# A change to a kernel

A Trainium2 kernel in raw Bass. Each change is traced through the code before it is run; then its result is given, and at the end why.

## The inputs

From the reference program:

~~~python
kernel_name = 'mk_xattn_ffn_d1_seqx_r8_7d802f'
~~~

The reference program's inputs, by name, type and shape:

~~~text
x: float32 [8, 56, 128]
ctx_768: float32 [8, 1500, 96]
L0_xattn_Wq: float32 [128, 512]
L0_xattn_Wk: float32 [96, 512]
L0_xattn_Wv: float32 [96, 512]
L0_xattn_Wout: float32 [512, 128]
L0_xattn_bout: float32 [128]
L0_ffn_clip_x: float32 [1]
L0_ffn_clip_down: float32 [1]
L0_ffn_w_gate: float32 [352, 128]
L0_ffn_w_up: float32 [352, 128]
L0_ffn_w_down: float32 [128, 352]
~~~

## The kernel

This version passes the check below. Parts that the changes do not touch are left out, as marked.

~~~python
import concourse.bass as bass
from concourse import mybir
from contextlib import ExitStack
F32 = mybir.dt.float32
F32R = mybir.dt.float32r
BF16 = mybir.dt.bfloat16
ACT = mybir.ActivationFunctionType
ALU = mybir.AluOpType
AX = mybir.AxisListType
B, S, D = 8, 56, 128
M, C = 1500, 96
H, DH = 8, 64
F = 352
KT = 125
T = M // KT
HQ = H * S
G = 4
GQ = HQ // G
MC = 500
NM = M // MC
CHUNKS = G * NM
PAIRS = B // 2
TOK = 2 * S
ALLTOK = B * S
LAG = 3
NATIVE = (2, 5, 8, 11)
SPLIT = tuple(t for t in range(T) if t not in NATIVE)
# ... lines 28 to 35 stand in the diff
QMAX = 127.0
ROUND = 1.5 * 2.0 ** 23
HALVES = [slice(0, ALLTOK // 2), slice(ALLTOK // 2, ALLTOK)]
FT = [(0, 128), (128, 128), (256, 96)]
def chunks_at(b, t):
# ... lines 41 to 44 left out
    if b == 0:
        return [(1, c) for c in range(sum(FIRST_CHUNK_PLAN[:t]), sum(FIRST_CHUNK_PLAN[:t + 1]))]
# ... lines 47 to 54 stand in the diff
            return stack.enter_context(nc.sbuf_tensor(name, shape, dt))
        def ps(name, cols=512, dt=F32):
            return stack.enter_context(nc.psum_tensor(name, [128, cols], dt))
        def sem(name):
# ... lines 59 to 70 stand in the diff
        stats = sb("stats", [TOK, PAIRS, 6])
        mv = sb("mv", [TOK, PAIRS, 2])
        rstd = sb("rstd", [TOK, PAIRS])
        veps = sb("veps", [TOK, PAIRS])
        nt = sb("nt", [TOK, PAIRS])
        minus_half = sb("minus_half", [TOK, PAIRS])
        xn = sb("xn", [TOK, PAIRS, D])
        xnT = sb("xnT", [D, ALLTOK])
# ... lines 79 to 83 left out
        q_hi = sb("q_hi", [C + 1, B, HQ], F32R)
        q_lo = sb("q_lo", [C, B, HQ], F32R)
        ctxT_in = [sb(f"ctxT_in{p}", [C, M]) for p in range(2)]
        ctxT_hi = [sb(f"ctxT_hi{p}", [C + 1, M], F32R) for p in range(3)]
        ctxT_lo = [sb(f"ctxT_lo{p}", [C, M], F32R) for p in range(2)]
        ctx_in = [sb(f"ctx_in{p}", [KT, NS, C]) for p in range(2)]
        ctx_hi = [sb(f"ctx_hi{p}", [KT, NS, D], F32R) for p in range(2)]
        ctx_lo = [sb(f"ctx_lo{p}", [KT, NS, C], F32R) for p in range(2)]
        ctx_nat = [sb(f"ctx_nat{p}", [KT, NN, D]) for p in range(2)]
        chunk_max = sb("chunk_max", [GQ, G, NM])
        maxima = [sb(f"maxima{p}", [GQ, G]) for p in range(2)]
        e_full = sb("e_full", [KT, RING, HQ])
# ... lines 96 to 100 left out
        attn = sb("attn", [C, H, 2, S])
# ... lines 102 to 124 left out
        ht1, ht2 = sb("ht1", [128, 3, ALLTOK]), sb("ht2", [128, 3, ALLTOK], BF16)
        hq = sb("hq", [128, 3, ALLTOK], BF16)
        x1T, y = sb("x1T", [D, ALLTOK]), sb("y", [D, ALLTOK])
# ... lines 128 to 148 stand in the diff
            xhT_made x1T_made x1T_copied xmax3_step xmax_step xmax_spread xscale_made x_raised x_quantised
            gate_made up_made up2_made silu_made h_made last_h_made h_step hmax_ready hmax_spread hs_made
# ... lines 151 to 156 stand in the diff
        norm_half = [sem(f"norm_half{k}") for k in range(2)]
        max_moved = [sem(f"max_moved{p}") for p in range(2)]
        block = stack.enter_context(nc.Block())
# ... lines 160 to 167 stand in the diff
            if b == 0:
# ... lines 169 to 174 stand in the diff
                sp.dma_start(ctxT_in[b % 2][:, :], ctxT_d[b, :, :]).then_inc(ctxT_loaded[b % 2], 16)
            def load_ctx(b):
                sp.dma_start(ctx_in[b % 2][:, :, :].rearrange("k t c -> k (t c)"), ctx_d[b, :, 0:NS * C])\
                    .then_inc(ctx_loaded[b % 2], 16)
            def load_nat(b):
# ... lines 180 to 197 stand in the diff
            sp.dma_start(wu[0:96, 2, :], wu_d[256:F, :]).then_inc(s.ffn_loaded, 16)
            sp.dma_start(wd[:, :], wd_d).then_inc(s.ffn_loaded, 16)
            wait_ctxT_lo(sp, 0)
            load_ctxT(2)
            sp.wait_ge(s.ctx_lo_made, 2)
# ... lines 203 to 219 left out
        def _(pool):
            pool.memset(ident[:, :], 0.0).then_inc(s.ident_made, 1)
            pool.wait_ge(s.ident_made, 1)
            pool.memset(minus_half[:, :], -0.5).then_inc(s.consts_made, 1)
            pool.wait_ge(s.consts_made, 1)
# ... lines 225 to 256 stand in the diff
                                   q_hi[0:C, 1:B, h * S:(h + 1) * S], ALU.subtract).then_inc(s.q_lo_made, 1)
            for n in range(T * B):
                b, t = divmod(n, T)
                if t in SPLIT:
                    k = n % RING
# ... lines 262 to 267 stand in the diff
                        .then_inc(s.pow2_made, 1)
            pool.wait_ge(s.veps2_made, PAIRS)
            pool.tensor_tensor(rstd2[:, :], veps2[:, :], minus_half[:, 0:1], ALU.pow).then_inc(s.pow2_made, 1)
            pool.wait_ge(s.silu_made, 3)
            pool.wait_ge(s.up2_made, 1)
            for cols in HALVES:
                pool.tensor_tensor(hh[0:96, 2, cols], silu[0:96, 2, cols], up2[:, cols], ALU.mult)\
                    .then_inc(s.last_h_made, 1)
        @block.scalar
# ... lines 277 to 325 stand in the diff
                    .then_inc(s.ctxT_hi_made, 1)
            def split_ctx_hi(b, k):
                if k == 0:
                    act.wait_ge(ctx_loaded[b % 2], 16 * (b // 2 + 1))
                    if b >= 2:
                        act.wait_ge(s.pv_done, T * (b - 1))
                tiles = slice(k * HALF_S, (k + 1) * HALF_S)
                act.activation(ctx_hi[b % 2][:, tiles, 0:C], ctx_in[b % 2][:, tiles, :], ACT.Copy)\
                    .then_inc(s.ctx_hi_made, 1)
# ... lines 335 to 346 stand in the diff
                if t in SPLIT:
                    act.activation(e_hi[:, k, :], p_s[n % 2][0:KT, 0:HQ], ACT.Exp, scale=SCALE)\
# ... lines 349 to 378 left out
            for f, (f0, fn) in enumerate(FT):
                act.wait_ge(s.gate_made, f + 1)
                act.activation(silu[0:fn, f, :], g_banks[f][0:fn, 0:ALLTOK], ACT.Silu,
                               scale=xscale[0:fn, f:f + 1]).then_inc(s.silu_made, 1)
# ... lines 383 to 391 left out
        def _(dve):
            dve.memset(filler[:, :], 0.0).then_inc(s.filler_made, 1)
            dve.memset(warm[:, :], 0.0).then_inc(s.warm_made, 1)
            dve.memset(hmax[:, :], 0.0)
# ... lines 396 to 421 stand in the diff
                    dve.wait_ge(s.scored, T * (b - 1))
                dve.tensor_tensor(ctxT_lo[b % 2][:, key_piece(k)], ctxT_in[b % 2][:, key_piece(k)],
                                  ctxT_hi[b % 3][0:C, key_piece(k)], ALU.subtract).then_inc(s.ctxT_lo_made, 1)
            def split_ctx_lo(b, k):
                if b == 0:
                    dve.wait_ge(s.first_ctx_hi_made, 1)
                else:
                    dve.wait_ge(s.ctx_hi_made, 2 * (b - 1) + k + 1)
                if k == 0 and b >= 2:
                    dve.wait_ge(s.pv_done, T * (b - 1))
                tiles = slice(k * HALF_S, (k + 1) * HALF_S)
                dve.tensor_tensor(ctx_lo[b % 2][:, tiles, :], ctx_in[b % 2][:, tiles, :], ctx_hi[b % 2][:, tiles, 0:C],
                                  ALU.subtract).then_inc(s.ctx_lo_made, 1)
            def chunk(b, c):
                dve.wait_ge(s.max_scored, CHUNKS * b + c + 1)
# ... lines 437 to 458 stand in the diff
                    dve.wait_ge(s.pv_done, T * b + T)
                    dve.transpose(den_t[:, :], p_o[par][C:128, 0:HQ]).then_inc(s.norm_step, 1)
                elif step == 1:
                    dve.wait_ge(s.norm_step, done + 1)
# ... lines 463 to 477 left out
            def normalise_last():
# ... lines 479 to 492 left out
                def rows(k, cols, blocks, heads):
# ... lines 494 to 496 left out
                def scale(k, cols, blocks, heads):
# ... lines 498 to 510 left out
                rows(*halves[1])
                scale(*halves[1])
# ... lines 513 to 518 stand in the diff
                elif step == 1:
                    dve.wait_ge(s.x1_made, p + 1)
                    dve.bn_stats(stats2[:, :], x1_now[:, :]).then_inc(s.ln2_step, 1)
# ... lines 522 to 538 left out
            def quantise_weights():
# ... lines 540 to 559 left out
                for n, (w, q, r, cols) in enumerate(jobs):
                    dve.wait_ge(s.w_step2, 1 + n)
                    dve.tensor_scalar(q, wt2[0:w.shape[0], cols], -QMAX - 1, None, ALU.max)\
# ... lines 563 to 584 stand in the diff
                        split_ctx_lo(b + 1, (t - 5) // 2)
                    if b % 2 == 0 and b and t >= T - 3:
                        for step in ((0,), (1,), (2, 3))[t - (T - 3)]:
# ... lines 588 to 644 left out
            for k, cols in enumerate(HALVES):
                dve.wait_ge(s.last_h_made, k + 1)
                last = largest(2 + k, 2, cols)
# ... lines 648 to 674 left out
            for k, cols in enumerate(HALVES):
                dve.wait_ge(s.y_made, k + 1)
                dve.scalar_tensor_tensor(y[:, cols], y_banks[k][:, 0:ALLTOK // 2], hs[:, 0:1], x1T[:, cols],
                                         ALU.mult, ALU.add).then_inc(s.y_step, 1)
        @block.tensor
        def _(pe):
            def busy(n, bank):
                for _ in range(n):
# ... lines 683 to 709 stand in the diff
                b, t = divmod(n, T)
                if t == 0:
# ... lines 712 to 717 stand in the diff
                o = p_s[n % 2][0:KT, 0:HQ]
                pe.matmul(o, ctxT_lo[b % 2][:, keys], q_hi[0:C, b, :], start=True, stop=False)
                pe.matmul(o, ctxT_hi[b % 3][0:C, keys], q_lo[:, b, :], start=False, stop=False)
                if t == 0:
                    pe.wait_ge(max_moved[b % 2], 16 * G * (b // 2 + 1))
                pe.matmul(o, ctxT_hi[b % 3][:, keys], q_hi[:, b, :], start=False, stop=True).then_inc(s.scored, 1)
            def weighted(n):
# ... lines 725 to 734 stand in the diff
                        pe.wait_ge(nat_loaded[b % 2], 16 * (b // 2 + 1))
# ... lines 736 to 747 left out
                pe.wait_ge(s.lo_made, splits_before(n) + 1)
                pe.matmul(o[:, 0:HQ], ctx_hi[b % 2][:, j, :], e_lo[:, k, :], start=False, stop=(t == T - 1),
                          skip_group_check=True).then_inc(s.pv_done, 1)
# ... lines 751 to 773 stand in the diff
                for f, (f0, fn) in enumerate(FT):
                    if k < 2:
                        last = pe.transpose(o[:, f0:f0 + fn], (wg_q, wu_q)[k][0:fn, f, :], ident16[0:fn, 0:fn])
                    else:
# ... lines 778 to 833 stand in the diff
                weighted(n)
# ... lines 835 to 871 left out
            for f, (f0, fn) in enumerate(FT):
                pe.wait_ge(s.h_quantised, f + 1)
                for k, cols in enumerate(HALVES):
                    last = pe.matmul(y_banks[k][:, 0:ALLTOK // 2], wdT[0:fn, f, :], hq[0:fn, f, cols],
# ... lines 876 to 878 left out
def newton(dve, r, t, v, step, n):
    dve.tensor_tensor(t, r, r, ALU.mult).then_inc(step, 1)
    dve.wait_ge(step, n + 1)
    dve.tensor_tensor(t, t, v, ALU.mult).then_inc(step, 1)
    dve.wait_ge(step, n + 2)
    dve.scalar_tensor_tensor(r, t, 3.0, r, ALU.subtract, ALU.mult).then_inc(step, 1)
    dve.wait_ge(step, n + 3)
def kernel(x, ctx_768, L0_xattn_Wq, L0_xattn_Wk, L0_xattn_Wv, L0_xattn_Wout, L0_xattn_bout,
# ... lines 887 to 892 left out
    arrays = {
# ... lines 894 to 906 stand in the diff
    nc = bacc.Bacc("TRN2", target_bir_lowering=False, num_devices=1)
    args = [nc.dram_tensor(k, v.shape, mybir.dt.from_np(v.dtype), kind="ExternalInput").ap() for k, v in arrays.items()]
    out = nc.dram_tensor("out_d", (D, ALLTOK), F32, kind="ExternalOutput").ap()
# ... lines 910 to 913 left out
~~~

## The check

Each version is built for the chip and then run in the instruction-level simulator with its race detector on. The run must end, and the outputs must be finite and agree with the reference within bounds. A version can fail by a data race, a semaphore race, a deadlock, NaN or inf, wrong values, a read of memory that it has not written, or a refusal by the build. The simulator fills memory that was never written with NaN and refuses most reads of bytes that still belong to an earlier tile.

## Change 1, to the kernel above

~~~diff
--- before.py
+++ after.py
@@ -28,8 +28,8 @@
 NS, NN = len(SPLIT), len(NATIVE)
 HALF_S = NS // 2
 FIRST_CHUNK_PLAN = (0, 1, 1, 1, 1, 1, 1, 2, 2, 2)
-FIRST_QUERY_PLAN = (1, 2, 2, 3)
-DVE_HEADS = 2
+FULL_HEADS = 3
+HP = H // 2
 RING = 4
 SCALE = DH ** -0.5
 EPS = 1e-5
@@ -47,8 +47,7 @@
     return [(b + 1, t + 2)]
 def splits_before(n):
     return NS * (n // T) + sum(t < n % T for t in SPLIT)
-def program(nc, x_d, ctxT_d, ctx_d, wqT_d, wkT_d, wvT_d, wout_d, bout_d, clipx_d, clipd_d,
-            wg_d, wu_d, wd_d, out_d):
+def program(nc, x_d, ctxT_d, ctx_d, wqT_d, wkT_d, wvT_d, wout_d, misc_d, wg_d, wu_d, wd_d, out_d):
     stack = ExitStack()
     with stack:
         def sb(name, shape, dt=F32):
@@ -59,12 +58,11 @@
             return stack.enter_context(nc.semaphore(name))
         ident = sb("ident", [128, 128])
         ident16 = sb("ident16", [128, 128], BF16)
-        wqT, wkT = sb("wqT", [DH, H, D]), sb("wkT", [DH, H, C])
-        wvT, wout = sb("wvT", [DH, H, C]), sb("wout", [DH, H, D])
-        wqk = sb("wqk", [D, H, C])
-        wvo = sb("wvo", [C, H, D])
-        bout = sb("bout", [TOK, D])
-        clips = sb("clips", [128, 2])
+        wqT, wkT = sb("wqT", [2 * DH, HP, D]), sb("wkT", [2 * DH, HP, C])
+        wvT, wout = sb("wvT", [2 * DH, HP, C]), sb("wout", [2 * DH, HP, D])
+        wqk = sb("wqk", [D, 2, HP, C])
+        wvo = sb("wvo", [C, 2, HP, D])
+        misc = sb("misc", [128, D + 2])
         sig127 = sb("sig127", [128, 2])
         x_in = sb("x_in", [TOK, PAIRS, D])
         xb = sb("xb", [TOK, PAIRS, D])
@@ -128,21 +126,24 @@
         warm = sb("warm", [1, 2])
         filler = sb("filler", [128, 1], BF16)
         q_full = [buf[0:C, j, S:ALLTOK] for buf in (silu, hh, ht1) for j in range(3)]
-        p_s = [ps(f"p_s{i}") for i in range(2)]
+        p_sw = ps("p_sw", 2 * 512)
         p_m = ps("p_m", NM * 512)
-        p_o = [ps(f"p_o{i}") for i in range(2)]
-        p_x = ps("p_x")
+        p_n = ps("p_n", NM * 512)
+        p_s = [p_sw[:, 512 * i:512 * i + 512] for i in range(2)]
         p_mb = [p_m[:, 512 * i:512 * i + 512] for i in range(NM)]
-        q_banks = [p_s[0], p_s[1], p_o[0], p_o[1]]
+        p_nb = [p_n[:, 512 * i:512 * i + 512] for i in range(NM)]
+        p_o, p_x = p_nb[0:2], p_nb[2]
+        q_banks = [p_s[0], p_s[1], p_s[0], p_s[1], p_mb[0], p_mb[1], p_x, p_o[1]]
+        first_q = [p_s[0][0:C, 384:496], p_s[1][0:C, 384:496], p_s[0][0:C, 0:GQ], p_s[0][0:C, GQ:2 * GQ]]
         g_banks = [p_s[0], p_s[1], p_x]
         u_banks = p_mb
         xh_banks = [p_o[0], p_s[1]]
         y_banks = [p_o[0], p_o[1]]
         names = """
-            x_loaded qk_loaded vo_loaded bias_loaded ffn_loaded filler_made warm_made ident_made consts_made ones_made
-            ln_step pow_made xn_made xnT_made xnT_copied wqk_made wqk_copied wvo_made wvo_copied clip_exp clip_step
-            first_q_made first_q_hi_made first_q_full_made first_ctxT_hi_made first_ctxT_lo_made first_ctx_hi_made first_q_lo_made q_made q_hi_made q_full_made q_lo_made
-            last_q_lo_made row_made ctxT_hi_made ctxT_lo_made ctx_hi_made ctx_lo_made
+            x0_loaded x_loaded vo_loaded misc_loaded ffn_loaded filler_made warm_made ident_made consts_made ones_made
+            ln_step ln0_step pow_made xn_made xnT_made xnT_copied wqk_made wqk_copied wvo_made wvo_copied clip_exp clip_step
+            first_q_made first_q_hi_made first_q_full_made ctxT0_hi_made ctxT0_rest_made ctxT1_hi_made first_ctxT_lo_made first_ctx_hi_made
+            first_q_lo_made first_max_made xb_made q_made q_hi_made q_full_made q_lo_made last_q_lo_made row_made ctxT_hi_made ctxT_lo_made ctx_hi_made ctx_lo_made
             max_scored chunk_max_made max_made scored exp_made lo_made pv_done norm_step attn_made last_attn_made
             projected x1_made x1_kept ln2_step veps2_made pow2_made x_centred xh_made
             w_step w_step2 w_quantised wT_made wT_copied
@@ -151,6 +152,8 @@
             h_step2 h_raised h_quantised y_made y_step out_stored""".split()
         sems = {n: sem(n) for n in names}
         s = type("Sems", (), sems)
+        qk_loaded = [sem(f"qk_loaded{k}") for k in range(2)]
+        first_ctxT_loaded = [sem(f"first_ctxT_loaded{k}") for k in range(NM)]
         ctxT_loaded = [sem(f"ctxT_loaded{p}") for p in range(2)]
         ctx_loaded = [sem(f"ctx_loaded{p}") for p in range(2)]
         nat_loaded = [sem(f"nat_loaded{p}") for p in range(2)]
@@ -160,8 +163,12 @@
         def key_piece(k):
             return slice(k * MC, (k + 1) * MC)
         def wait_ctxT_hi(eng, b, k):
-            if b < 2:
-                eng.wait_ge(s.first_ctxT_hi_made, b + 1)
+            if b == 0 and k == 0:
+                eng.wait_ge(s.ctxT0_hi_made, 1)
+            elif b == 0:
+                eng.wait_ge(s.ctxT0_rest_made, k)
+            elif b == 1:
+                eng.wait_ge(s.ctxT1_hi_made, k + 1)
             else:
                 eng.wait_ge(s.ctxT_hi_made, NM * (b - 2) + k + 1)
         def wait_ctxT_lo(eng, b):
@@ -169,6 +176,11 @@
                 eng.wait_ge(s.first_ctxT_lo_made, 1)
             else:
                 eng.wait_ge(s.ctxT_lo_made, NM * b)
+        def wait_ctxT_in(eng, b):
+            if b % 2:
+                eng.wait_ge(ctxT_loaded[1], 16 * (b // 2 + 1))
+            else:
+                eng.wait_ge(ctxT_loaded[0], 16 * (b // 2))
         @block.sync
         def _(sp):
             def load_ctxT(b):
@@ -180,18 +192,22 @@
                 sp.dma_start(ctx_nat[b % 2][:, :, 0:C],
                              ctx_d[b, :, NS * C:T * C].rearrange("k (t c) -> k t c", c=C)).then_inc(nat_loaded[b % 2], 16)
             def move_max(b, g):
-                sp.wait_ge(s.max_made, G * b + g + 1)
+                sp.wait_ge(s.max_made, G * (b - 1) + g + 1)
                 sp.dma_start(q_hi[C:C + 1, b, g * GQ:(g + 1) * GQ].bitcast(F32),
                              maxima[b % 2][:, g:g + 1]).then_inc(max_moved[b % 2], 16)
-            sp.dma_start(x_in[:, :, :], x_d).then_inc(s.x_loaded, 16)
-            sp.dma_start(wqT[:, :, :], wqT_d).then_inc(s.qk_loaded, 16)
-            load_ctxT(0)
-            sp.wait_ge(s.qk_loaded, 32)
-            load_ctxT(1)
+            sp.dma_start(x_in[:, 0, :], x_d[:, 0, :]).then_inc(s.x0_loaded, 16)
+            sp.dma_start(wqT[:, 0:2, :], wqT_d[:, 0:2, :]).then_inc(qk_loaded[0], 16)
+            sp.dma_start(x_in[:, 1:PAIRS, :], x_d[:, 1:PAIRS, :]).then_inc(s.x_loaded, 16)
+            for k in range(NM):
+                sp.dma_start(ctxT_in[0][:, key_piece(k)], ctxT_d[0, :, key_piece(k)]).then_inc(first_ctxT_loaded[k], 16)
             load_ctx(0)
             load_nat(0)
+            load_ctxT(1)
             load_ctx(1)
             load_nat(1)
+            sp.dma_start(wvT[:, :, :], wvT_d).then_inc(s.vo_loaded, 16)
+            sp.dma_start(wout[:, :, :], wout_d).then_inc(s.vo_loaded, 16)
+            sp.dma_start(misc[:, :], misc_d).then_inc(s.misc_loaded, 16)
             sp.dma_start(wg[:, 0:2, :], wg_d[0:256, :].rearrange("(t p) h -> p t h", p=128)).then_inc(s.ffn_loaded, 16)
             sp.dma_start(wg[0:96, 2, :], wg_d[256:F, :]).then_inc(s.ffn_loaded, 16)
             sp.dma_start(wu[:, 0:2, :], wu_d[0:256, :].rearrange("(t p) h -> p t h", p=128)).then_inc(s.ffn_loaded, 16)
@@ -225,32 +241,34 @@
             pool.affine_select(out=ident[:, :], in_=ident[:, :], compare_op=ALU.not_equal, fill=1.0,
                                base=0, pattern=[[-1, 128]], channel_multiplier=1).then_inc(s.ident_made, 1)
             pool.wait_ge(s.ident_made, 2)
-            pool.tensor_copy(ident16[:, :], ident[:, :]).then_inc(s.ident_made, 1)
-            pool.wait_ge(s.ident_made, 3)
             pool.memset(ctxT_hi[0][C:C + 1, :].bitcast(F32), -1.0).then_inc(s.ones_made, 1)
             pool.wait_ge(s.ones_made, 1)
+            pool.wait_ge(s.ln0_step, 3)
+            pool.tensor_tensor(rstd[:, 0:1], veps[:, 0:1], minus_half[:, 0:1], ALU.pow).then_inc(s.pow_made, 1)
+            pool.wait_ge(s.pow_made, 1)
             pool.memset(ctx_hi[0][:, :, C:D].bitcast(F32), 1.0).then_inc(s.ones_made, 1)
             pool.wait_ge(s.ones_made, 2)
+            pool.wait_ge(s.ln_step, 3)
+            pool.tensor_tensor(rstd[:, 1:PAIRS], veps[:, 1:PAIRS], minus_half[:, 1:PAIRS], ALU.pow)\
+                .then_inc(s.pow_made, 1)
+            pool.wait_ge(s.pow_made, 2)
             pool.memset(ctx_nat[0][:, :, C:D], 1.0).then_inc(s.ones_made, 1)
             pool.wait_ge(s.ones_made, 3)
-            pool.wait_ge(s.ln_step, 3)
-            pool.tensor_tensor(rstd[:, :], veps[:, :], minus_half[:, :], ALU.pow).then_inc(s.pow_made, 1)
-            pool.wait_ge(s.pow_made, 1)
-            pool.memset(ctxT_hi[1][C:C + 1, :].bitcast(F32), -1.0).then_inc(s.ones_made, 1)
-            pool.wait_ge(s.ones_made, 4)
-            pool.memset(ctx_hi[1][:, :, C:D].bitcast(F32), 1.0).then_inc(s.ones_made, 1)
-            pool.wait_ge(s.ones_made, 5)
-            pool.memset(ctx_nat[1][:, :, C:D], 1.0).then_inc(s.ones_made, 1)
-            pool.wait_ge(s.ones_made, 6)
-            pool.memset(ctxT_hi[2][C:C + 1, :].bitcast(F32), -1.0).then_inc(s.ones_made, 1)
-            pool.wait_ge(s.ones_made, 7)
-            wait_ctxT_hi(pool, 0, 0)
+            for k in range(1, NM):
+                pool.wait_ge(first_ctxT_loaded[k], 16)
+                pool.tensor_copy(ctxT_hi[0][0:C, key_piece(k)], ctxT_in[0][:, key_piece(k)]).then_inc(s.ctxT0_rest_made, 1)
+                pool.wait_ge(s.ctxT0_rest_made, k)
+            pool.wait_ge(s.ctxT0_hi_made, 1)
             pool.tensor_tensor(ctxT_lo[0][:, :], ctxT_in[0][:, :], ctxT_hi[0][0:C, :], ALU.subtract)\
                 .then_inc(s.first_ctxT_lo_made, 1)
             pool.wait_ge(s.first_q_full_made, G)
             pool.tensor_tensor(q_lo[:, 0, :], e_full[0:C, 0, :], q_hi[0:C, 0, :], ALU.subtract)\
                 .then_inc(s.first_q_lo_made, 1)
-            for h in range(H - DVE_HEADS):
+            pool.wait_ge(ctx_loaded[0], 16)
+            pool.tensor_copy(ctx_hi[0][:, :, 0:C], ctx_in[0][:, :, :]).then_inc(s.first_ctx_hi_made, 1)
+            pool.memset(ctxT_hi[1][C:C + 1, :].bitcast(F32), -1.0).then_inc(s.ones_made, 1)
+            pool.wait_ge(s.ones_made, 4)
+            for h in range(FULL_HEADS):
                 pool.wait_ge(s.q_full_made, h + 1)
                 pool.tensor_tensor(q_lo[:, 1:B, h * S:(h + 1) * S],
                                    q_full[h].rearrange("p (b i) -> p b i", i=S),
@@ -262,6 +280,20 @@
                     pool.wait_ge(s.exp_made, 2 * n + 2)
                     pool.tensor_tensor(e_lo[:, k, :], e_full[:, k, :], e_hi[:, k, :], ALU.subtract)\
                         .then_inc(s.lo_made, 1)
+                if n == 4:
+                    pool.memset(ctx_hi[1][:, :, C:D].bitcast(F32), 1.0).then_inc(s.ones_made, 1)
+                    pool.wait_ge(s.ones_made, 5)
+                    pool.memset(ctx_nat[1][:, :, C:D], 1.0).then_inc(s.ones_made, 1)
+                    pool.wait_ge(s.ones_made, 6)
+                if n == 7:
+                    pool.memset(ctxT_hi[2][C:C + 1, :].bitcast(F32), -1.0).then_inc(s.ones_made, 1)
+                if n == T + 2:
+                    pool.wait_ge(s.misc_loaded, 16)
+                    pool.tensor_tensor(xb[:, :, :], x_in[:, :, :],
+                                       misc[0:TOK, 0:D].unsqueeze(1).to_broadcast([TOK, PAIRS, D]), ALU.add)\
+                        .then_inc(s.xb_made, 1)
+                if n == T + 5:
+                    pool.tensor_copy(ident16[:, :], ident[:, :]).then_inc(s.ident_made, 1)
                 if b % 2 and b >= 3 and t == 1:
                     pool.wait_ge(s.veps2_made, (b - 1) // 2)
                     pool.tensor_tensor(rstd2[:, :], veps2[:, :], minus_half[:, 0:1], ALU.pow)\
@@ -277,49 +309,46 @@
         def _(act):
             act.wait_ge(s.warm_made, 1)
             act.activation(warm[:, :], warm[:, :], ACT.Exp)
-            act.dma_start(wkT[:, :, :], wkT_d).then_inc(s.qk_loaded, 16)
-            act.dma_start(clips[:, 0:1], clipx_d).then_inc(s.bias_loaded, 16)
-            act.dma_start(clips[:, 1:2], clipd_d).then_inc(s.bias_loaded, 16)
-            act.dma_start(bout[:, :], bout_d).then_inc(s.bias_loaded, 16)
-            act.dma_start(wvT[:, :, :], wvT_d).then_inc(s.vo_loaded, 16)
-            act.dma_start(wout[:, :, :], wout_d).then_inc(s.vo_loaded, 16)
+            act.dma_start(wkT[:, 0:2, :], wkT_d[:, 0:2, :]).then_inc(qk_loaded[0], 16)
+            act.dma_start(wkT[:, 2:HP, :], wkT_d[:, 2:HP, :]).then_inc(qk_loaded[1], 16)
+            act.dma_start(wqT[:, 2:HP, :], wqT_d[:, 2:HP, :]).then_inc(qk_loaded[1], 16)
             for k in range(2):
                 act.wait_ge(s.wqk_made, k + 1)
-                act.activation(wqk[:, 4 * k:4 * k + 4, :],
-                               p_mb[k][:, 0:4 * C].rearrange("p (h c) -> p h c", c=C), ACT.Copy)\
+                act.activation(wqk[:, :, 2 * k:2 * k + 2, :].rearrange("d k j c -> d k (j c)"),
+                               p_sw[:, :].rearrange("d (k c) -> d k c", k=2)[:, :, 2 * k * C:(2 * k + 2) * C], ACT.Copy)\
                     .then_inc(s.wqk_copied, 1)
                 if k == 0:
                     act.wait_ge(s.xnT_made, 1)
                     act.activation(xnT[:, 0:TOK], p_mb[2][:, 0:TOK], ACT.Copy, scale=-0.5).then_inc(s.xnT_copied, 1)
             for g in range(G):
                 act.wait_ge(s.first_q_made, g + 1)
-                act.activation(q_hi[0:C, 0, g * GQ:(g + 1) * GQ], q_banks[g][0:C, 0:GQ], ACT.Copy)\
-                    .then_inc(s.first_q_hi_made, 1)
+                act.activation(q_hi[0:C, 0, g * GQ:(g + 1) * GQ], first_q[g], ACT.Copy).then_inc(s.first_q_hi_made, 1)
+            for g in range(G):
+                act.activation(e_full[0:C, 0, g * GQ:(g + 1) * GQ], first_q[g], ACT.Copy)\
+                    .then_inc(s.first_q_full_made, 1)
             act.wait_ge(s.xnT_made, 2)
-            act.activation(xnT[:, TOK:ALLTOK], p_x[:, TOK:ALLTOK], ACT.Copy, scale=-0.5).then_inc(s.xnT_copied, 1)
-            for g in range(G):
-                act.activation(e_full[0:C, 0, g * GQ:(g + 1) * GQ], q_banks[g][0:C, 0:GQ], ACT.Copy)\
-                    .then_inc(s.first_q_full_made, 1)
-            act.wait_ge(s.bias_loaded, 48)
-            act.activation(sig127[:, :], clips[:, :], ACT.Exp, scale=-1.0).then_inc(s.clip_exp, 1)
+            act.activation(xnT[:, TOK:ALLTOK], p_s[1][:, 0:ALLTOK - TOK], ACT.Copy, scale=-0.5).then_inc(s.xnT_copied, 1)
             def row_copy(k, cols):
                 act.wait_ge(s.row_made, k + 1)
-                act.activation(q_hi[C:C + 1, 0, cols], p_x[C:C + 1, cols], ACT.Copy)\
+                act.activation(q_hi[C:C + 1, 0, cols], p_mb[2][C:C + 1, cols], ACT.Copy)\
                     .then_inc(max_moved[0], 8 * G)
-            for h in range(H):
-                q_psum = q_banks[h % 4][0:C, S:ALLTOK]
-                if h == H - DVE_HEADS - 1:
-                    row_copy(0, slice(0, 3 * GQ))
-                if h == H - DVE_HEADS:
-                    row_copy(1, slice(3 * GQ, HQ))
+            def split_q(h):
+                q_psum = q_banks[h][0:C, S:ALLTOK]
                 act.wait_ge(s.q_made, h + 1)
                 act.activation(q_hi[0:C, 1:B, h * S:(h + 1) * S], q_psum.rearrange("p (b i) -> p b i", i=S), ACT.Copy)\
                     .then_inc(s.q_hi_made, 1)
-                if h < H - DVE_HEADS:
+                if h < FULL_HEADS:
                     act.activation(q_full[h], q_psum, ACT.Copy).then_inc(s.q_full_made, 1)
+            for h in range(3):
+                split_q(h)
+            row_copy(0, slice(0, 3 * GQ))
+            split_q(3)
+            row_copy(1, slice(3 * GQ, HQ))
+            split_q(4)
+            split_q(5)
             def split_ctxT_hi(b, k):
                 if k == 0:
-                    act.wait_ge(ctxT_loaded[b % 2], 16 * (b // 2 + 1))
+                    wait_ctxT_in(act, b)
                     if b >= 3:
                         act.wait_ge(s.scored, T * (b - 2))
                 act.activation(ctxT_hi[b % 3][0:C, key_piece(k)], ctxT_in[b % 2][:, key_piece(k)], ACT.Copy)\
@@ -335,12 +364,16 @@
             for n in range(T * B):
                 b, t = divmod(n, T)
                 k = n % RING
-                if b == 0 and t in (2, 6):
-                    part = t // 4
-                    act.wait_ge(s.wvo_made, part + 1)
-                    act.activation(wvo[:, 4 * part:4 * part + 4, :],
-                                   p_x[0:C, 0:4 * D].rearrange("p (h c) -> p h c", c=D), ACT.Copy)\
-                        .then_inc(s.wvo_copied, 1)
+                if b == 0 and t in (1, 2):
+                    split_q(5 + t)
+                if b == 1 and t == T - 1:
+                    act.wait_ge(s.wvo_made, 1)
+                    for k, bank in enumerate((p_o[0], p_x)):
+                        act.activation(wvo[:, k, :, :], bank[0:C, 0:HP * D].rearrange("p (j c) -> p j c", c=D), ACT.Copy)\
+                            .then_inc(s.wvo_copied, 1)
+                if b == 1 and t == 2:
+                    act.wait_ge(s.misc_loaded, 16)
+                    act.activation(sig127[:, :], misc[:, D:D + 2], ACT.Exp, scale=-1.0).then_inc(s.clip_exp, 1)
                 act.wait_ge(s.scored, n + 1)
                 if n >= RING:
                     act.wait_ge(s.pv_done, n - RING + 1)
@@ -396,26 +429,55 @@
             dve.memset(rounding[:, 0:1], ROUND)
             dve.memset(rounding[:, 1:2], QMAX + 1 - ROUND)
             dve.memset(wmax[:, :], 1.0).then_inc(s.w_step, 1)
+            dve.wait_ge(s.x0_loaded, 16)
+            dve.bn_stats(stats[:, 0, :], x_in[:, 0, :]).then_inc(s.ln0_step, 1)
+            dve.wait_ge(s.ln0_step, 1)
+            dve.bn_aggr(mv[:, 0, :], stats[:, 0, :]).then_inc(s.ln0_step, 1)
+            dve.wait_ge(s.ln0_step, 2)
+            dve.tensor_scalar(veps[:, 0:1], mv[:, 0, 1:2], EPS, None, ALU.add).then_inc(s.ln0_step, 1)
             dve.wait_ge(s.x_loaded, 16)
-            for p in range(PAIRS):
+            for p in range(1, PAIRS):
                 last = dve.bn_stats(stats[:, p, :], x_in[:, p, :])
             last.then_inc(s.ln_step, 1)
+            dve.wait_ge(s.ln0_step, 3)
+            dve.wait_ge(s.pow_made, 1)
+            dve.scalar_tensor_tensor(nt[:, 0:1], rstd[:, 0:1], rstd[:, 0:1], veps[:, 0:1], ALU.mult, ALU.mult)\
+                .then_inc(s.ln0_step, 1)
+            dve.wait_ge(s.ln0_step, 4)
+            dve.scalar_tensor_tensor(rstd[:, 0:1], nt[:, 0:1], 3.0, rstd[:, 0:1], ALU.subtract, ALU.mult)\
+                .then_inc(s.ln0_step, 1)
+            dve.wait_ge(s.ln0_step, 5)
+            def centre(p):
+                dve.tensor_scalar(xn[:, p, :], x_in[:, p, :], mv[:, p, 0:1], rstd[:, p:p + 1],
+                                  ALU.subtract, ALU.mult).then_inc(s.xn_made, 1)
+            centre(0)
             dve.wait_ge(s.ln_step, 1)
-            for p in range(PAIRS):
+            for p in range(1, PAIRS):
                 last = dve.bn_aggr(mv[:, p, :], stats[:, p, :])
             last.then_inc(s.ln_step, 1)
             dve.wait_ge(s.ln_step, 2)
-            dve.tensor_scalar(veps[:, :], mv[:, :, 1], EPS, None, ALU.add).then_inc(s.ln_step, 1)
+            dve.tensor_scalar(veps[:, 1:PAIRS], mv[:, 1:PAIRS, 1], EPS, None, ALU.add).then_inc(s.ln_step, 1)
+            dve.wait_ge(first_ctxT_loaded[0], 16)
+            dve.tensor_copy(ctxT_hi[0][0:C, key_piece(0)], ctxT_in[0][:, key_piece(0)]).then_inc(s.ctxT0_hi_made, 1)
             dve.wait_ge(s.ln_step, 3)
-            dve.wait_ge(s.pow_made, 1)
-            newton(dve, rstd[:, :], nt[:, :], veps[:, :], s.ln_step, 3)
-            for p in range(PAIRS):
-                dve.tensor_scalar(xn[:, p, :], x_in[:, p, :], mv[:, p, 0:1], rstd[:, p:p + 1],
-                                  ALU.subtract, ALU.mult).then_inc(s.xn_made, 1)
-            def first_ctxT_hi(b):
-                dve.wait_ge(ctxT_loaded[b], 16)
-                dve.tensor_copy(ctxT_hi[b][0:C, :], ctxT_in[b][:, :]).then_inc(s.first_ctxT_hi_made, 1)
-            first_ctxT_hi(0)
+            dve.wait_ge(s.pow_made, 2)
+            newton(dve, rstd[:, 1:PAIRS], nt[:, 1:PAIRS], veps[:, 1:PAIRS], s.ln_step, 3)
+            for p in range(1, PAIRS):
+                centre(p)
+            def ctxT1_hi(k):
+                if k == 0:
+                    dve.wait_ge(ctxT_loaded[1], 16)
+                dve.tensor_copy(ctxT_hi[1][0:C, key_piece(k)], ctxT_in[1][:, key_piece(k)]).then_inc(s.ctxT1_hi_made, 1)
+            def first_max(g):
+                dve.wait_ge(s.max_scored, NM * (g + 1))
+                banks = (p_m, p_n)[g % 2][0:GQ, :].rearrange("p (k c) -> p k c", k=NM)
+                dve.reduce_max(maxima[0][:, g:g + 1], banks[:, :, 0:MC], AX.XY).then_inc(s.first_max_made, 1)
+            def split_q_lo(h):
+                dve.wait_ge(s.q_hi_made, h + 1)
+                heads_q = slice(h * S, (h + 1) * S)
+                dve.tensor_tensor(q_lo[:, 1:B, heads_q],
+                                  q_banks[h][0:C, S:ALLTOK].rearrange("p (b i) -> p b i", i=S),
+                                  q_hi[0:C, 1:B, heads_q], ALU.subtract).then_inc(s.last_q_lo_made, 1)
             def split_ctxT_lo(b, k):
                 wait_ctxT_hi(dve, b, k)
                 if k == 0 and b >= 2:
@@ -437,22 +499,10 @@
                 dve.reduce_max(chunk_max[:, c // NM, c % NM:c % NM + 1], p_mb[c % NM][0:GQ, 0:MC], AX.X)\
                     .then_inc(s.chunk_max_made, 1)
             def group(b, g):
-                dve.wait_ge(s.chunk_max_made, CHUNKS * b + NM * g + NM)
+                dve.wait_ge(s.chunk_max_made, CHUNKS * (b - 1) + NM * g + NM)
                 dve.reduce_max(maxima[b % 2][:, g:g + 1], chunk_max[:, g, :], AX.X).then_inc(s.max_made, 1)
-            for c in range(CHUNKS):
-                chunk(0, c)
-                if c >= NM and c % NM == 0:
-                    group(0, c // NM - 1)
-            group(0, G - 1)
-            first_ctxT_hi(1)
-            dve.wait_ge(ctx_loaded[0], 16)
-            dve.tensor_copy(ctx_hi[0][:, :, 0:C], ctx_in[0][:, :, :]).then_inc(s.first_ctx_hi_made, 1)
-            for h in range(H - DVE_HEADS, H):
-                dve.wait_ge(s.q_hi_made, h + 1)
-                heads_q = slice(h * S, (h + 1) * S)
-                dve.tensor_tensor(q_lo[:, 1:B, heads_q],
-                                  q_banks[h % 4][0:C, S:ALLTOK].rearrange("p (b i) -> p b i", i=S),
-                                  q_hi[0:C, 1:B, heads_q], ALU.subtract).then_inc(s.last_q_lo_made, 1)
+            for g in range(G):
+                first_max(g)
             def normalise(b, par, step):
                 done = 5 * b
                 if step == 0:
@@ -513,6 +563,8 @@
             def residual(p, step, last=False):
                 if step == 0:
                     dve.wait_ge(s.projected, p + 1)
+                    if p == 0:
+                        dve.wait_ge(s.xb_made, 1)
                     dve.tensor_tensor(x1_now[:, :], p_x[0:TOK, 0:D],
                                       xb[:, p, :], ALU.add)\
                         .then_inc(s.x1_made, 1)
@@ -563,22 +615,32 @@
                         .then_inc(s.w_quantised, 1)
             for b in range(B):
                 if b == 0:
+                    split_q_lo(3)
+                    split_q_lo(4)
+                    split_q_lo(5)
+                    ctxT1_hi(0)
                     split_ctx_lo(0, 0)
-                    split_ctx_lo(0, 1)
-                    dve.wait_ge(s.bias_loaded, 48)
-                    dve.tensor_tensor(xb[:, :, :], x_in[:, :, :],
-                                      bout[:, :].unsqueeze(1).to_broadcast([TOK, PAIRS, D]), ALU.add)
-                    dve.wait_ge(s.clip_exp, 1)
-                    dve.tensor_scalar(sig127[:, :], sig127[:, :], 1.0, QMAX, ALU.add, ALU.mult)\
-                        .then_inc(s.clip_step, 1)
-                    dve.wait_ge(s.clip_step, 1)
-                    dve.reciprocal(sig127[:, :], sig127[:, :])
                 for t in range(T):
                     at = chunks_at(b, t)
                     for nb, c in at:
                         chunk(nb, c)
-                    if t <= 2 and b + 1 < B:
+                    if b == 0 and t in (1, 2):
+                        ctxT1_hi(t)
+                    if b == 0 and t in (3, 4):
+                        split_q_lo(t + 3)
+                    if b == 0 and t == 2:
+                        split_ctx_lo(0, 1)
+                    if b == 0 and t in (6, 8, 9):
+                        split_ctxT_lo(1, (6, 8, 9).index(t))
+                    if t <= 2 and 0 < b < B - 1:
                         split_ctxT_lo(b + 1, t)
+                    if b == 1 and t == 8:
+                        dve.wait_ge(s.clip_exp, 1)
+                        dve.tensor_scalar(sig127[:, :], sig127[:, :], 1.0, QMAX, ALU.add, ALU.mult)\
+                            .then_inc(s.clip_step, 1)
+                    if b == 1 and t == 9:
+                        dve.wait_ge(s.clip_step, 1)
+                        dve.reciprocal(sig127[:, :], sig127[:, :])
                     if 3 <= t <= 7 and b:
                         normalise(b - 1, (b - 1) % 2, t - 3)
                     if t in (5, 7) and b + 1 < B:
@@ -683,27 +745,40 @@
                     pe.matmul(bank[:, :], filler[:, :].to_broadcast([128, 128]),
                               filler[:, :].to_broadcast([128, 512]), start=True, stop=True)
             pe.wait_ge(s.filler_made, 1)
-            busy(11, p_x)
-            pe.wait_ge(s.qk_loaded, 32)
-            for h in range(H):
-                last = pe.matmul(p_mb[h // 4][:, (h % 4) * C:(h % 4 + 1) * C], wqT[:, h, :], wkT[:, h, :],
-                                 start=True, stop=True)
-                if h % 4 == 3:
+            busy(8, p_x)
+            for j in range(HP):
+                if j % 2 == 0:
+                    pe.wait_ge(qk_loaded[j // 2], 32)
+                for k in range(2):
+                    rows = slice(k * DH, (k + 1) * DH)
+                    last = pe.matmul(p_s[k][:, j * C:(j + 1) * C], wqT[rows, j, :], wkT[rows, j, :],
+                                     start=True, stop=True)
+                if j % 2:
                     last.then_inc(s.wqk_made, 1)
-                if h == 3:
-                    pe.wait_ge(s.ident_made, 2)
-                    pe.wait_ge(s.xn_made, 1)
-                    pe.transpose(p_mb[2][:, 0:TOK], xn[:, 0, :], ident[0:TOK, 0:TOK]).then_inc(s.xnT_made, 1)
-            def max_chunk(b, c, first=False):
+            pe.wait_ge(s.ident_made, 2)
+            pe.wait_ge(s.xn_made, 1)
+            pe.transpose(p_mb[2][:, 0:TOK], xn[:, 0, :], ident[0:TOK, 0:TOK]).then_inc(s.xnT_made, 1)
+            busy(2, p_x)
+            def first_max_chunks(g):
+                pe.wait_ge(s.first_q_hi_made, g + 1)
+                if g >= 2:
+                    pe.wait_ge(s.first_max_made, g - 1)
+                for k in range(NM):
+                    if g == 0:
+                        wait_ctxT_hi(pe, 0, k)
+                    pe.matmul((p_mb, p_nb)[g % 2][k][0:GQ, 0:MC], q_hi[0:C, 0, g * GQ:(g + 1) * GQ],
+                              ctxT_hi[0][0:C, key_piece(k)], start=True, stop=True).then_inc(s.max_scored, 1)
+            def max_chunk(b, c):
                 g, k = c // NM, c % NM
                 if g == 0:
                     wait_ctxT_hi(pe, b, k)
-                if first:
-                    pe.wait_ge(s.first_q_hi_made, g + 1)
-                elif b == 1:
-                    pe.wait_ge(s.q_hi_made, H)
-                if CHUNKS * b + c >= NM:
-                    pe.wait_ge(s.chunk_max_made, CHUNKS * b + c - NM + 1)
+                if b == 1 and k == 0:
+                    pe.wait_ge(s.q_hi_made, 2 * g + 2)
+                if b == 1 and c < 2:
+                    pe.wait_ge(s.last_q_lo_made, c + 2)
+                done = CHUNKS * (b - 1) + c - NM + 1
+                if done > 0:
+                    pe.wait_ge(s.chunk_max_made, done)
                 pe.matmul(p_mb[k][0:GQ, 0:MC], q_hi[0:C, b, g * GQ:(g + 1) * GQ],
                           ctxT_hi[b % 3][0:C, key_piece(k)], start=True, stop=True).then_inc(s.max_scored, 1)
             def scores(n):
@@ -712,6 +787,9 @@
                     wait_ctxT_lo(pe, b)
                     if b == 0:
                         pe.wait_ge(s.first_q_lo_made, 1)
+                        pe.wait_ge(s.q_full_made, FULL_HEADS)
+                if n == 1:
+                    pe.wait_ge(s.last_q_lo_made, 1)
                 if n >= 2:
                     pe.wait_ge(s.exp_made, 2 * (n - 1))
                 keys = slice(t * KT, (t + 1) * KT)
@@ -725,10 +803,12 @@
                 b, t = divmod(n, T)
                 k, o = n % RING, p_o[b % 2]
                 if t == 0:
-                    if b < 2:
-                        pe.wait_ge(s.last_q_lo_made, DVE_HEADS)
-                    else:
+                    if b == 1:
+                        pe.wait_ge(s.last_q_lo_made, H - FULL_HEADS)
+                    elif b >= 2:
                         pe.wait_ge(s.attn_made, b - 1)
+                    if b == 2:
+                        pe.wait_ge(s.wvo_copied, 2)
                 if t in NATIVE:
                     j = NATIVE.index(t)
                     if j == 0:
@@ -751,23 +831,23 @@
             def project(p):
                 pe.wait_ge(s.attn_made, 2 * p + 2)
                 for h in range(H):
-                    last = pe.matmul(p_x[0:TOK, 0:D], attn[:, h, :, :].rearrange("c b i -> c (b i)"), wvo[:, h, :],
+                    last = pe.matmul(p_x[0:TOK, 0:D], attn[:, h, :, :].rearrange("c b i -> c (b i)"), wvo[:, h % 2, h // 2, :],
                                      start=(h == 0), stop=(h == H - 1))
                 last.then_inc(s.projected, 1)
             def project_last(p):
                 for h in range(H):
                     pe.wait_ge(s.last_attn_made, 1 + h // 4)
-                    last = pe.matmul(p_x[0:TOK, 0:D], attn[:, h, :, :].rearrange("c b i -> c (b i)"), wvo[:, h, :],
+                    last = pe.matmul(p_x[0:TOK, 0:D], attn[:, h, :, :].rearrange("c b i -> c (b i)"), wvo[:, h % 2, h // 2, :],
                                      start=(h == 0), stop=(h == H - 1))
                 last.then_inc(s.projected, 1)
-            def weights_vo(k):
-                if k == 0:
-                    pe.wait_ge(s.vo_loaded, 32)
-                else:
-                    pe.wait_ge(s.wvo_copied, k)
-                for j in range(4):
-                    last = pe.matmul(p_x[0:C, j * D:(j + 1) * D], wvT[:, 4 * k + j, :], wout[:, 4 * k + j, :],
-                                     start=True, stop=True)
+            def weights_vo():
+                pe.wait_ge(s.vo_loaded, 32)
+                pe.wait_ge(s.attn_made, 1)
+                for j in range(HP):
+                    for k, bank in enumerate((p_o[0], p_x)):
+                        rows = slice(k * DH, (k + 1) * DH)
+                        last = pe.matmul(bank[0:C, j * D:(j + 1) * D], wvT[rows, j, :], wout[rows, j, :],
+                                         start=True, stop=True)
                 last.then_inc(s.wvo_made, 1)
             def transpose_weights(k):
                 o = p_mb[k].bitcast(BF16)
@@ -778,56 +858,64 @@
                         last = pe.transpose(o[0:fn, f * D:(f + 1) * D], wd_q[:, f0:f0 + fn], ident16[:, :])
                 last.then_inc(s.wT_made, 1)
             def query(h):
-                if h < 4:
-                    pe.wait_ge(s.first_q_full_made, h + 1)
+                if h < 2:
+                    pe.wait_ge(s.first_q_full_made, G)
+                    pe.wait_ge(s.xnT_copied, 2)
+                elif h < 4:
+                    pe.wait_ge(s.q_full_made, h - 1)
+                elif h < 6:
+                    pe.wait_ge(s.first_max_made, G - 1)
                 else:
-                    pe.wait_ge(s.q_full_made, h - 3)
-                pe.matmul(q_banks[h % 4][0:C, S:ALLTOK], wqk[:, h, :], xnT[:, S:ALLTOK], start=True, stop=True)\
+                    pe.wait_ge(s.first_max_made, G)
+                pe.matmul(q_banks[h][0:C, S:ALLTOK], wqk[:, h % 2, h // 2, :], xnT[:, S:ALLTOK], start=True, stop=True)\
                     .then_inc(s.q_made, 1)
             def row(g):
-                return pe.matmul(p_x[C:C + 1, g * GQ:(g + 1) * GQ], maxima[0][:, g:g + 1], ident[0:GQ, 0:GQ],
+                return pe.matmul(p_mb[2][C:C + 1, g * GQ:(g + 1) * GQ], maxima[0][:, g:g + 1], ident[0:GQ, 0:GQ],
                                  start=True, stop=True)
-            busy(1, p_x)
             pe.wait_ge(s.xnT_copied, 1)
-            for h in range(H):
-                if h % 4 == 0:
-                    pe.wait_ge(s.wqk_copied, h // 4 + 1)
-                last = pe.matmul(q_banks[h // 2][0:C, (h % 2) * S:(h % 2 + 1) * S], wqk[:, h, :],
-                                 xnT[:, 0:S], start=True, stop=True)
-                if h % 2:
-                    last.then_inc(s.first_q_made, 1)
+            for g in range(G):
+                if g % 2 == 0:
+                    pe.wait_ge(s.wqk_copied, g // 2 + 1)
+                for k in range(2):
+                    last = pe.matmul(first_q[g][:, k * S:(k + 1) * S], wqk[:, k, g, :], xnT[:, 0:S], start=True, stop=True)
+                last.then_inc(s.first_q_made, 1)
+            first_max_chunks(0)
+            first_max_chunks(1)
             for p in range(1, PAIRS):
                 pe.wait_ge(s.xn_made, p + 1)
-                last = pe.transpose(p_x[:, p * TOK:(p + 1) * TOK], xn[:, p, :], ident[0:TOK, 0:TOK])
+                last = pe.transpose(p_s[1][:, (p - 1) * TOK:p * TOK], xn[:, p, :], ident[0:TOK, 0:TOK])
             last.then_inc(s.xnT_made, 1)
-            heads = iter(range(H))
-            for g, n_heads in enumerate(FIRST_QUERY_PLAN):
-                for k in range(NM):
-                    max_chunk(0, NM * g + k, first=True)
-                if g == 0:
-                    pe.wait_ge(s.xnT_copied, 2)
-                for k in range(n_heads):
-                    if g == G - 1 and k == 1:
-                        pe.wait_ge(s.max_made, G - 1)
-                        for i in range(G - 1):
-                            last = row(i)
-                        last.then_inc(s.row_made, 1)
-                    query(next(heads))
-            pe.wait_ge(s.ones_made, 7)
-            pe.wait_ge(max_moved[0], 8 * G)
-            pe.wait_ge(s.max_made, G)
+            query(0)
+            first_max_chunks(2)
+            query(1)
+            first_max_chunks(3)
+            query(2)
+            query(3)
+            query(4)
+            for g in range(G - 1):
+                last = row(g)
+            last.then_inc(s.row_made, 1)
+            query(5)
+            pe.wait_ge(s.ones_made, 3)
+            pe.wait_ge(s.first_max_made, G)
             row(G - 1).then_inc(s.row_made, 1)
             for n in range(T * B):
                 b, t = divmod(n, T)
                 if n == T:
-                    pe.wait_ge(s.q_lo_made, H - DVE_HEADS)
+                    pe.wait_ge(s.q_lo_made, FULL_HEADS)
+                    pe.wait_ge(s.last_q_lo_made, H - FULL_HEADS)
+                    pe.wait_ge(s.ones_made, 6)
+                if n == 2 * T:
+                    pe.wait_ge(s.ones_made, 7)
                 scores(n)
                 for nb, c in chunks_at(b, t):
                     max_chunk(nb, c)
                 if b % 2 == 0 and b and t == 8:
                     project((b - 2) // 2)
-                if b == 0 and t in (1, 5):
-                    weights_vo(t // 4)
+                if b == 0 and t in (1, 2):
+                    query(5 + t)
+                if b == 1 and t == T - 2:
+                    weights_vo()
                 if n >= LAG:
                     weighted(n - LAG)
             for n in range(T * B - LAG, T * B):
@@ -894,13 +982,13 @@
         "x_in_d": a["x"].reshape(PAIRS, TOK, D).transpose(1, 0, 2),
         "ctxT_d": ctx.transpose(0, 2, 1),
         "ctx_d": ctx.reshape(B, T, KT, C)[:, SPLIT + NATIVE].transpose(0, 2, 1, 3).reshape(B, KT, T * C),
-        "wqT_d": a["L0_xattn_Wq"].reshape(D, H, DH).transpose(2, 1, 0),
-        "wkT_d": a["L0_xattn_Wk"].reshape(C, H, DH).transpose(2, 1, 0),
-        "wvT_d": a["L0_xattn_Wv"].reshape(C, H, DH).transpose(2, 1, 0),
-        "wout_d": a["L0_xattn_Wout"].reshape(H, DH, D).transpose(1, 0, 2),
-        "bout_d": np.broadcast_to(a["L0_xattn_bout"][None], (TOK, D)),
-        "clipx_d": np.broadcast_to(a["L0_ffn_clip_x"][None], (128, 1)),
-        "clipd_d": np.broadcast_to(a["L0_ffn_clip_down"][None], (128, 1)),
+        "wqT_d": a["L0_xattn_Wq"].reshape(D, HP, 2, DH).transpose(2, 3, 1, 0).reshape(2 * DH, HP, D),
+        "wkT_d": a["L0_xattn_Wk"].reshape(C, HP, 2, DH).transpose(2, 3, 1, 0).reshape(2 * DH, HP, C),
+        "wvT_d": a["L0_xattn_Wv"].reshape(C, HP, 2, DH).transpose(2, 3, 1, 0).reshape(2 * DH, HP, C),
+        "wout_d": a["L0_xattn_Wout"].reshape(HP, 2, DH, D).transpose(1, 2, 0, 3).reshape(2 * DH, HP, D),
+        "misc_d": np.concatenate([np.broadcast_to(a["L0_xattn_bout"][None], (128, D)),
+                                  np.broadcast_to(a["L0_ffn_clip_x"][None], (128, 1)),
+                                  np.broadcast_to(a["L0_ffn_clip_down"][None], (128, 1))], axis=1),
         "wg_d": a["L0_ffn_w_gate"], "wu_d": a["L0_ffn_w_up"], "wd_d": a["L0_ffn_w_down"],
     }
     arrays = {k: np.ascontiguousarray(v) for k, v in arrays.items()}
~~~

### Trace

1. Inventory of the diff, in its order.
- Constants: FULL_HEADS=3 and HP=4 replace FIRST_QUERY_PLAN and DVE_HEADS.
- SBUF: weights are packed as [128, 4, ...], wqk is [D,2,4,C], wvo is [C,2,4,D], and misc is [128,130].
- PSUM: p_sw has 2 banks, p_m 3 and p_n 3. p_s, p_mb and p_nb are slices, p_o is p_nb[0:2], and p_x is p_nb[2]. q_banks and first_q are new maps.
- Semaphores: x0_loaded, misc_loaded, ln0_step, ctxT0_hi_made, ctxT0_rest_made, ctxT1_hi_made, first_max_made, xb_made, qk_loaded[2] and first_ctxT_loaded[3].
- SP: loads are split, and move_max counts from b-1.
- Pool: pow is split, and Pool takes the ctxT0 pieces, ctx_hi[0], late memsets, xb and late ident16.
- ACT: wqk copies come from p_sw, and there are first_q copies, split_q, row_copy from p_mb[2], and late wvo and sig127.
- DVE: layer norm is split, with first_max, split_q_lo and ctxT1_hi added.
- PE: row-tiled weight products, first_max_chunks, new query waits and weights_vo at n=22. The wait `max_moved[0], 8 * G` before the last row is gone.
- Host: head order is HP,2.

2. Space and layout. PSUM is 2+3+3 = 8 banks, exactly full. wqT falls from 8·128·4 = 4096 to 2048 bytes per partition, and the other weights shrink likewise. Head h = 2j+k sits at `wqk[:, h % 2, h // 2, :]`, and the host reshape (D,HP,2,DH) gives the same order. The copy of pass k takes columns 192k to 192k+192 of each bank into j = 2k and 2k+1. Values agree.

3. Layer norm. Pair 0: ln0_step 3, pow_made 1, then nt = r·r·v, then (nt-3)·r, reaching ln0_step 5. The factor -2 is removed by scale=-0.5. Pairs 1 to 3 go through `newton` with ln_step 3 to 6. Pool and DVE alternate without a cycle, since Pool needs ln0_step 3 and then ln_step 3, both issued before the DVE wait that needs the result.

4. ctxT of batch 0. DVE writes piece 0, and Pool writes 1 and 2. PE waits ctxT0_hi_made 1, then ctxT0_rest_made 1 and 2. The Pool subtraction waits for all three. `wait_ctxT_in` asks 16 for b=2 and 32 for b=4, since batch 0 no longer counts on ctxT_loaded[0]. This agrees.

5. First maxima. g=0 uses p_m and g=1 uses p_n. g=2 waits first_max_made 1 and g=3 waits 2. `first_max` reads [112,3,500] fp32, one tensor input from PSUM, legal for VectorE. query(4) goes to p_mb[0] and waits first_max_made 3, so the g=2 reader is gone. query(6) and query(7) use p_x and p_o[1] after first_max_made 4.

6. Reuse by later bytes. query(0) and query(1) wait first_q_full_made 4 and xnT_copied 2, query(2) waits q_full_made 1, and query(3) waits 2. scores(0) waits q_full_made 3, and scores(1) waits last_q_lo_made 1, after DVE has read head 3. For b=1, c=0 waits last_q_lo_made 2 (head 4) and c=1 waits 3 (head 5). weighted(12) waits 5, which frees p_o[1].

7. Could the main loop lock? ctxT1_hi(0) precedes the DVE loop, and ctxT1_hi(1) and (2) come at t=1 and t=2. PE needs counts 1, 2, 3 at t=1, 2, 3. Group 1 starts at t=4 needing q_hi_made 4, group 2 at t=7 needing 6, and group 3 at t=8 needing 8. ACT has split heads 6 and 7 at t=1 and t=2. No cycle appears. weights_vo at n=22 needs attn_made 1, from normalise(0) at b=1, t=3 to 7. weighted(24) waits wvo_copied 2 before retaking p_o[0].

8. Ones and ident16. PE waits ones_made 3 before the last row, 6 at n=12 and 7 at n=24, each after its memset. ident16 is now made at n=17. The calls that use it are left out, but PE consumes later lo_made counts from Pool long before the tail.

9. Row tiles. k=0 reads partitions 0:64 and writes p_s[0]. k=1 reads 64:128 and writes p_s[1]. weights_vo uses p_o[0] and p_x. The PSUM page of the Trainium skill forbids different row tiles in one bank at once, and this split observes that.

10. Does the same bank stay free of a second engine? After j=1 PE issues wqk_made 1, and ACT copies columns 0:192 of both p_sw banks. PE waits only qk_loaded[1], then writes columns 192:384 of the same banks. Nothing orders the pair. Before the change the two halves were in p_mb[0] and p_mb[1].

11. The next meeting is tighter. ACT finishes the xnT copy, raising xnT_copied to 1, and its next instruction is the k=1 copy, reading columns 192:384 of p_s[0] and p_s[1]. Its wait wqk_made 2 is already met, because the PE transpose comes after j=3. PE passes `pe.wait_ge(s.xnT_copied, 1)` and `wqk_copied, 1`, then writes first_q[0], p_s[0][0:96, 384:440]. The wait on wqk_copied 2 comes only at g=2. Both engines are released by the same event into bank p_s[0], quadrants 0 to 2. The bytes are disjoint but the bank is not. The Trainium skill's PSUM page says such accesses collide whatever the columns, and that guarding must be by bank and quadrant.

12. More of the same kind. first_q[2] goes to p_s[0] columns 0:112 while ACT may read first_q[0] at 384:496. The transposes fill p_s[1] columns 0:336 while ACT copies first_q[1] into e_full. row(3) writes p_mb[2], partition 96, columns 336:448, while row_copy(0) may read columns 0:336 there. The removed `max_moved[0], 8 * G` wait ordered exactly that last pair.

13. Weighing. Counts, values and space all close. What remains is unordered two-engine access to one PSUM bank, met first at wqk_made 1 and most surely at first_q[0] against the k=1 copy. If the detector judges by bytes alone, the version would pass, and that is the main doubt. By the bank rule, the forecast is a PSUM bank conflict between ACT and PE.

Verdict before the run: it fails with a data race (chance of passing: 47 in 100).

### Result

The version failed with a data race.

~~~text
PsumBankConflict: PSUM bank conflict (core 0): PE WRITE(p_sw) and the earlier Activation READ(p_sw) both use PSUM bank 0, partitions 0-31, and nothing orders them: the earlier instruction is Activation instruction #5 and engine PE is only synchronized with Activation instructions through #0.
Prior Instruction I-364 : ACT Activation wait:S[wqk_made]>=1 out=[dt.float32@wqk_set:[[768, 128], [384, 2], [1, 192]]] in=[dt.float32@p_sw_set:[[1024, 128], [512, 2], [1, 192]], 0, 1, 0] func=ActivationFunctionType.Copy  update:S[wqk_copied]++1
Current Instruction I-1525 :  PE Matmult wait:S[qk_loaded1]>=32 out=[dt.float32@p_sw_set+192:[[1024, 128], [1, 96]]] in=[dt.float32@wkT_set+192:[[384, 64], [1, 96]], dt.float32@wqT_set+256:[[512, 64], [1, 128]]] start_tensor_calc=True stop_tensor_calc=True tile_size=(64, 128) tile_position=(0, 0) 
~~~

## Trying a fix

Step 10: I-1525 (PE, `p_sw+192`) against I-364 (Activation #5, `wqk_made` 1), bank 0; PE is synchronized through #0. Steps 11 and 12 need separate banks or waits too. Separately, the `wvo` copy loop overwrites `k`: at n=23 slot 3 becomes 1, likely misplacing the native exponentials.

~~~diff
--- before.py
+++ after.py
@@ -135,5 +135,5 @@
         p_o, p_x = p_nb[0:2], p_nb[2]
         q_banks = [p_s[0], p_s[1], p_s[0], p_s[1], p_mb[0], p_mb[1], p_x, p_o[1]]
-        first_q = [p_s[0][0:C, 384:496], p_s[1][0:C, 384:496], p_s[0][0:C, 0:GQ], p_s[0][0:C, GQ:2 * GQ]]
+        first_q = [p_s[0][0:C, 384:496], p_s[0][0:C, 0:GQ], p_s[1][0:C, 384:496], p_s[1][0:C, 0:GQ]]
         g_banks = [p_s[0], p_s[1], p_x]
         u_banks = p_mb
@@ -316,5 +316,5 @@
                 act.wait_ge(s.wqk_made, k + 1)
                 act.activation(wqk[:, :, 2 * k:2 * k + 2, :].rearrange("d k j c -> d k (j c)"),
-                               p_sw[:, :].rearrange("d (k c) -> d k c", k=2)[:, :, 2 * k * C:(2 * k + 2) * C], ACT.Copy)\
+                               (p_sw, p_m)[k][:, 0:2 * 512].rearrange("d (k c) -> d k c", k=2)[:, :, 0:2 * C], ACT.Copy)\
                     .then_inc(s.wqk_copied, 1)
                 if k == 0:
@@ -322,5 +322,5 @@
                     act.activation(xnT[:, 0:TOK], p_mb[2][:, 0:TOK], ACT.Copy, scale=-0.5).then_inc(s.xnT_copied, 1)
             for g in range(G):
-                act.wait_ge(s.first_q_made, g + 1)
+                act.wait_ge(s.first_q_made, 2 * (g // 2) + 2)
                 act.activation(q_hi[0:C, 0, g * GQ:(g + 1) * GQ], first_q[g], ACT.Copy).then_inc(s.first_q_hi_made, 1)
             for g in range(G):
@@ -369,6 +369,6 @@
                 if b == 1 and t == T - 1:
                     act.wait_ge(s.wvo_made, 1)
-                    for k, bank in enumerate((p_o[0], p_x)):
-                        act.activation(wvo[:, k, :, :], bank[0:C, 0:HP * D].rearrange("p (j c) -> p j c", c=D), ACT.Copy)\
+                    for half, bank in enumerate((p_o[0], p_x)):
+                        act.activation(wvo[:, half, :, :], bank[0:C, 0:HP * D].rearrange("p (j c) -> p j c", c=D), ACT.Copy)\
                             .then_inc(s.wvo_copied, 1)
                 if b == 1 and t == 2:
@@ -752,5 +752,5 @@
                 for k in range(2):
                     rows = slice(k * DH, (k + 1) * DH)
-                    last = pe.matmul(p_s[k][:, j * C:(j + 1) * C], wqT[rows, j, :], wkT[rows, j, :],
+                    last = pe.matmul((p_s, p_mb)[j // 2][k][:, (j % 2) * C:(j % 2 + 1) * C], wqT[rows, j, :], wkT[rows, j, :],
                                      start=True, stop=True)
                 if j % 2:
@@ -882,4 +882,5 @@
             first_max_chunks(0)
             first_max_chunks(1)
+            pe.wait_ge(s.first_q_full_made, G)
             for p in range(1, PAIRS):
                 pe.wait_ge(s.xn_made, p + 1)
@@ -898,4 +899,5 @@
             query(5)
             pe.wait_ge(s.ones_made, 3)
+            pe.wait_ge(max_moved[0], 8 * G)
             pe.wait_ge(s.first_max_made, G)
             row(G - 1).then_inc(s.row_made, 1)
~~~

The second weight pass uses `p_mb[0]` and `p_mb[1]`, which PE retakes only after `first_q_hi_made` 1. Each pair of first queries is complete before ACT reads its bank; the transposes wait for `first_q_full_made` 4, and the last row for the first `row_copy`. Every added wait rests on earlier work, so no cycle appears. No PSUM is added. Unprinted lines and conversions moved to Pool remain the risk; the odds still favour passing. Chance of passing: 77 in 100.

The patched version failed with a data race.

~~~text
RaceCondition: Serialization hazard (Pool instruction with Q7 core 6 writing SBUF partitions 96-111 then Pool instruction with Q7 core 0 writing SBUF partitions 96-111): the earlier instruction is Pool instruction #18 and engine Pool is only synchronized with Pool instructions through #15 when the current instruction issues; two Q7 cores both reading, or both writing, the same 16 SBUF partitions at the same time can corrupt data and hang the Pool engine (seen on trn2 hardware). Make the Pool engine wait for the earlier instruction's completion before it issues the current one.
Earlier instruction:
I-199 :  PL TensorCopy wait:S[ctx_loaded0]>=16 out=[dt.float32r@ctx_hi0_set:[[1024, 125], [128, 8], [1, 96]]] in=[dt.float32@ctx_in0_set:[[768, 125], [1, 768]]]  update:S[first_ctx_hi_made]++1
Current instruction:
[cut]
~~~

### A second try, on top of the first

The run gets past the reported PSUM conflict and shows a second fault it hid: overlapping Pool cores. Pool #18, I-199, copies `ctx_hi[0]` on 125 partitions from partition 0, so core 6 writes 96-111. The current instruction is cut; the next Pool line is `pool.memset(ctxT_hi[1][C:C + 1, :]`, starting at partition 96, hence on core 0. Moving both there left no wait between them; Pool is synchronized only through #15. A wait for `first_ctx_hi_made` 1 supplies the order. The change made the same slip at n=7: `e_lo` spans 125 partitions from 0, and then the `ctxT_hi[2]` memset starts at 96. Its sixth `lo_made` must precede that memset, and `ones_made` 7 must precede the `e_lo` of n=9.

~~~diff
--- before.py
+++ after.py
@@ -267,4 +267,5 @@
             pool.wait_ge(ctx_loaded[0], 16)
             pool.tensor_copy(ctx_hi[0][:, :, 0:C], ctx_in[0][:, :, :]).then_inc(s.first_ctx_hi_made, 1)
+            pool.wait_ge(s.first_ctx_hi_made, 1)
             pool.memset(ctxT_hi[1][C:C + 1, :].bitcast(F32), -1.0).then_inc(s.ones_made, 1)
             pool.wait_ge(s.ones_made, 4)
@@ -287,5 +288,7 @@
                     pool.wait_ge(s.ones_made, 6)
                 if n == 7:
+                    pool.wait_ge(s.lo_made, splits_before(n) + 1)
                     pool.memset(ctxT_hi[2][C:C + 1, :].bitcast(F32), -1.0).then_inc(s.ones_made, 1)
+                    pool.wait_ge(s.ones_made, 7)
                 if n == T + 2:
                     pool.wait_ge(s.misc_loaded, 16)
~~~

Each added wait names an earlier increment issued by Pool itself, so none can lock. At n=7 `splits_before` gives 5, for tiles 0, 1, 3, 4 and 6, and tile 7 has already been issued, so the count 6 is reachable. The other printed Pool memsets at partition 96 already have waits on both sides. A later fault in the loop or an unprinted line could still show, but passing is more likely. Chance of passing: 80 in 100.

The patched version passed the check.

The passing run shows that, with the added waits, the reported Pool hazard is gone and no further fault shows. It was not run on a chip. The patch cures the fault. The tries together give up some overlap: ACT reads first queries in pairs, and the transposes wait for all `e_full` copies. "The other printed Pool memsets at partition 96" is one, `ctxT_hi[0]`. No run tested the n=7 waits or the `wvo` rename alone, and its "likely" is a guess about left-out lines.

## Why change 1 failed

The deciding rule of the first fault, in the message and on the Trainium skill's PSUM page, is one engine at a time per bank and 32-partition quadrant. The earlier kernel kept the two halves of the weight product in `p_mb[0]` and `p_mb[1]`.

The second fault's rule is that Pool cores are counted from the start partition of the operand, and consecutive Pool instructions do not hold one core back for another. Two cores may therefore write the same 16 partitions at once unless Pool waits. Before the change, DVE wrote `ctx_hi[0]`, and both memsets were done, each with its `ones_made` wait, before any `e_lo`.

On a chip, the first fault does harm whenever the two accesses overlap in time: by the PSUM page it raises `PSUM_COLLISION`, and the read can return wrong data.

The trace in hindsight. The forecast was right. Step 10 decided it and names the reported pair. The result settles step 13's doubt: the detector judges by bank, not bytes.

Step 13 is false in "What remains is unordered two-engine access to one PSUM bank": the Pool core overlap remained too, and the trace never looked at the start partitions of Pool's operands. Its "values" were not settled either, since the `wvo` loop overwrites `k`, which held the ring slot. The use of `k` at t=11 is left out, so that effect is likely but not run.

The further pairs of steps 11 and 12 were not reported by a run of their own. The patched version removes them with other banks and waits. Step 8 rested partly on left-out lines about `ident16`.

To carry over. When a change packs several column ranges into one PSUM bank, check every pair of accesses by two different engines to the same bank and quadrant, reads and writes alike, whatever their columns. When it moves work to Pool or within Pool, compare the operands' start partitions with those of every earlier Pool instruction not yet waited for, and look for a wait wherever two cores both read or both write the same 16 partitions. When it adds an inner loop, check that its variable does not overwrite one used afterwards.
